# A change to a kernel

A Trainium2 kernel in raw Bass. Each change is traced through the code before it is run; then its result is given, and at the end why.

## The inputs

From the reference program:

~~~python
kernel_name = 'mk_gnn_ffn_d2_gnn_r8_d41df2'
~~~

The reference program's inputs, by name, type and shape:

~~~text
x: float32 [6250, 256]
src: int32 [100000]
dst: int32 [100000]
edge_weight: float32 [100000]
L0_gnn_W0: float32 [256, 256]
L0_gnn_as0: float32 [4, 64]
L0_gnn_ad0: float32 [4, 64]
L0_gnn_b0: float32 [256]
L0_gnn_W1: float32 [256, 256]
L0_gnn_as1: float32 [4, 64]
L0_gnn_ad1: float32 [4, 64]
L0_gnn_b1: float32 [256]
L0_gnn_W2: float32 [256, 256]
L0_gnn_as2: float32 [4, 64]
L0_gnn_ad2: float32 [4, 64]
L0_gnn_b2: float32 [256]
L0_ffn_Wr: float32 [256, 8]
L0_ffn_W1s: float32 [256, 1024]
L0_ffn_b1s: float32 [1024]
L0_ffn_W2s: float32 [1024, 256]
L0_ffn_b2s: float32 [256]
L0_ffn_W1p: float32 [8, 256, 1024]
L0_ffn_b1p: float32 [8, 1024]
L0_ffn_W2p: float32 [8, 1024, 256]
L0_ffn_b2p: float32 [8, 256]
L1_gnn_W1: float32 [256, 256]
L1_gnn_b1: float32 [256]
L1_gnn_W2: float32 [256, 256]
L1_gnn_b2: float32 [256]
L1_ffn_sW1: float32 [256, 256]
L1_ffn_sb1: float32 [256]
L1_ffn_sW2: float32 [256, 128]
L1_ffn_sb2: float32 [128]
L1_ffn_sW3: float32 [128, 256]
L1_ffn_sb3: float32 [256]
L1_ffn_eW1: float32 [4, 256, 128]
L1_ffn_eb1: float32 [4, 128]
L1_ffn_eW2: float32 [4, 128, 64]
L1_ffn_eb2: float32 [4, 64]
L1_ffn_eW3: float32 [4, 64, 256]
L1_ffn_eb3: float32 [4, 256]
L1_ffn_gW: float32 [256, 4]
L1_ffn_gb: float32 [4]
~~~

## The kernel

This version passes the check below. Parts that the changes do not touch are left out, as marked.

~~~python
from contextlib import ExitStack
import numpy as np
import concourse.bass as bass
from concourse import mybir
F32 = mybir.dt.float32
I32 = mybir.dt.int32
U32 = mybir.dt.uint32
BF16 = mybir.dt.bfloat16
ALU = mybir.AluOpType
ACT = mybir.ActivationFunctionType
AX = mybir.AxisListType
P = 128
D = 256
NN = 6250
NE = 100000
NT = -(-NN // P)
NP = NT * P
EC = -(-NE // P)
EP = EC * P
H = 4
# ... lines 21 to 28 left out
W = 4
GP = 7
GB = W * GP
NG = -(-EC // GB)
NU = NT + NG - 1
PACK = 16
# ... lines 35 to 44 left out
AW = D + 2 * H
# ... lines 46 to 63 left out
class Stage(ExitStack):
# ... lines 65 to 67 left out
    def sb(self, name, shape, dt=F32):
        self.kit.n += 1
        return self.enter_context(self.kit.nc.sbuf_tensor(f"{name}_{self.kit.n}", shape, dt))
    def ps(self, name, shape, dt=F32):
        self.kit.n += 1
        n = int(np.prod(shape[1:]))
        whole = self.enter_context(self.kit.nc.psum_tensor(f"{name}_{self.kit.n}", [P, -(-n // 512) * 512], dt))
# ... lines 75 to 79 left out
    def sem(self, name):
        self.kit.n += 1
        if not self.sems:
            self.callback(self.zero_sems)
        s = self.kit.nc.alloc_semaphore(f"{name}_{self.kit.n}")
        self.sems.append(s)
        return s
# ... lines 87 to 100 left out
        self.eng, self.sem, self.n = eng, sem, 0
# ... lines 102 to 105 left out
def ds(start, size=1):
    return bass.ds(start, size)
def constants(nc, kit, c):
    with kit.stage() as st:
# ... lines 110 to 113 left out
        with nc.Block() as block:
# ... lines 115 to 125 left out
            def _(dve):
                dve.wait_ge(counted, 1)
                nc.vector.tensor_copy(c.iota[:, :], iota_i[:, :]).then_inc(made, 1)
def step_tables(nc, kit, c, a):
    with kit.stage() as st:
        sb, ps, sem = st.sb, st.ps, st.sem
# ... lines 132 to 171 left out
        summed = sem("summed")
# ... lines 173 to 175 left out
        cleared = sem("cleared")
        laid = sem("laid")
        turned = sem("turned")
        kept = sem("kept")
        unit_col, unit_row = sem("unit_col"), sem("unit_row")
        sel = sb("sel", [P, GC, NT])
        with nc.Block() as block:
            @block.sync
            def _(sp):
# ... lines 185 to 189 left out
                sp.wait_ge(cleared, 2)
# ... lines 191 to 208 left out
            def _(pool):
                nc.gpsimd.iota(gnum_i[:, :], pattern=[[P, GC]], base=0, channel_multiplier=1).then_inc(numbered, 1)
                nc.gpsimd.iota(c.far_i[:, :], pattern=[[0, P]], base=FAR, channel_multiplier=0).then_inc(numbered, 1)
# ... lines 212 to 217 left out
            def _(dve):
                ch = Chain(dve, dve_own)
                v = nc.vector
                v.memset(rows_i[:, ROWC:GC, :], 0.0).then_inc(cleared, 1)
                v.memset(rows_w[:, ROWC:GC, :], 0.0).then_inc(cleared, 1)
# ... lines 223 to 241 left out
                dve.wait_ge(summed, 1)
# ... lines 243 to 312 left out
            def _(pe):
                pe.wait_ge(counted, 1)
                nc.tensor.matmul(pcol[:, 0:NT + 1], c.ones[:, :], below[:, :], start=True, stop=True).then_inc(summed, 1)
# ... lines 316 to 344 left out
        passed = [st.sem(f"passed{j}") for j in range(3)]
        NGB = GMAX // 8
        with nc.Block() as block:
            @block.vector
            def _(dve):
# ... lines 350 to 353 left out
                v.tensor_scalar(inside[:, :], c.drel[:, :], float(P), None, ALU.is_lt).then_inc(setup, 1)
# ... lines 355 to 372 left out
                ch.link(v.tensor_scalar(pair_f[:, 0:NT], pair_f[:, 0:NT], float(W * P), None, ALU.mult))
# ... lines 374 to 377 left out
            def _(act):
                act.sem_inc(moved, 2)
                with act.Fori(0, NGB // 2) as i:
                    for b in range(2):
                        act.wait_ge(colsum, i * 2 + (b + 3))
                        act.sem_inc(passed[1], 1)
                        nc.scalar.activation(step_cols[:, ds(i * 16 + b * 8, 8)], pcnt[b][:, :], ACT.Copy
                                             ).then_inc(moved, 1)
            @block.tensor
            def _(pe):
# ... lines 388 to 399 left out
                for k in range(GC):
# ... lines 401 to 406 left out
                    for m in range(2):
                        ins = nc.tensor.matmul(pfirst[:, m, :], tcol[:, m:m + P], sel[:, k, :],
                                               start=(k == 0), stop=(k == GC - 1), skip_group_check=True)
# ... lines 410 to 413 left out
def norm_stage(nc, kit, c, a, X, add, outs, want):
    project, turn = want == "project", want != "rows"
    with kit.stage() as st:
        sb, ps, sem = st.sb, st.ps, st.sem
# ... lines 418 to 429 left out
        summed = sem("summed")
        normed = sem("normed")
        turned = sem("turned")
        kept = sem("kept")
        rowed = sem("rowed")
        stored = sem("stored")
        passed = [sem(f"passed{k}") for k in range(4)]
# ... lines 437 to 446 left out
        with nc.Block() as block:
# ... lines 448 to 475 left out
            if want in ("rows", "both"):
                @block.sync
                def _(sp):
                    with sp.Fori(0, NB) as i:
                        if want == "rows":
# ... lines 481 to 483 left out
                        sp.dma_start(outs["rows"][ds(i * (UT * P), UT * P), :].rearrange("(k p) d -> p k d", p=P),
                                     outs["rows_sb"][:, ds(i * UT, UT), :]).then_inc(stored, 16)
                    sp.wait_ge(stored, 16 * NB)
            elif project:
                @block.sync
                def _(sp):
                    for k in range(UT):
                        sp.sem_inc(hstored[k], 16)
                    with sp.Fori(0, NB) as i:
                        for k in range(UT):
                            sp.wait_ge(hkept, i * UT + (k + 1 + UT))
                            r = ds((i * UT + k) * P, P)
                            sp.dma_start(outs["rows"][r, :], hs[:, k, 0:RW]).then_inc(hstored[k], 16)
# ... lines 497 to 499 left out
            def _(dve):
# ... lines 501 to 503 left out
                with dve.Fori(0, NB) as i:
                    o = i * 3
                    tiles = ds(i * UT, UT)
                    half = ds((i & 1) * UT, UT)
                    if add == "input":
                        dve.wait_ge(loaded, (i + 1) * 16)
                        dve.sem_inc(passed[0], 1)
                        if not project:
                            v.tensor_tensor(X[:, tiles, :], X[:, tiles, :], xin[:, half, :], ALU.add
                                            ).then_inc(summed, 1)
                    elif add == "scaled":
# ... lines 515 to 519 left out
                        ins.then_inc(summed, 1)
                    if not project and add != "none":
                        dve.wait_ge(summed, i + 1)
# ... lines 523 to 554 left out
            def _(act):
# ... lines 556 to 558 left out
                def part(i, steps):
                    for k in steps:
                        if want == "both" and k == 4:
                            act.wait_ge(normed, i * UT + UT)
                            act.sem_inc(passed[1], 1)
                            nc.scalar.activation(outs["rows_sb"][:, ds(i * UT, UT), :], xs[:, :, :], ACT.Copy
                                                 ).then_inc(rowed, 1)
                        if k < UT:
# ... lines 567 to 571 left out
                            nc.scalar.activation(to, pT[k % 2][:, :, :], ACT.Copy).then_inc(kept, 1)
                        if project and k:
# ... lines 574 to 577 left out
                            nc.scalar.activation(hs[:, m, :], pH[m % 2][:, :], ACT.Copy)
                            nc.scalar.activation(c.logit[:, ds(i * UT + m), :].rearrange("p o d -> p (o d)"),
                                                 pH[m % 2][:, D:D + 2 * H], ACT.Copy).then_inc(hkept, 1)
# ... lines 581 to 618 left out
def attention_weights(nc, kit, c, a):
    L = len(c.wps)
    with kit.stage() as st:
        sb, ps, sem = st.sb, st.ps, st.sem
# ... lines 623 to 627 left out
        clear, turned, kept, prod, done = sem("clear"), sem("turned"), sem("kept"), sem("prod"), sem("done")
        with nc.Block() as block:
            def load(eng, l):
                eng.dma_start(c.wps[l][:, :, 0:D], a[f"L0_gnn_W{l}"].rearrange("(k p) n -> p k n", p=P)
                              ).then_inc(loaded[l], 16)
                eng.dma_start(c.gbiases[l][:, :], a[f"L0_gnn_b{l}"].rearrange("(a n) -> a n", a=1)
                              .to_broadcast([P, D])).then_inc(loaded[l], 16)
# ... lines 635 to 674 left out
def block_tables(nc, kit, c):
    with kit.stage() as st:
        sb, ps, sem = st.sb, st.ps, st.sem
        far = sb("far", [2, TB * P - EP])
        none = sb("none", [H, TB * P - EP])
        cut = sb("cut", [1, 2, NG, 1])
        least = sb("least", [HB, 2, NG])
        turned = sb("turned", [NG, 2, HB])
        pt = ps("pt", [NG, 2, HB])
        filled, stored, cuts, loaded = sem("filled"), sem("stored"), sem("cuts"), sem("loaded")
        reduced, put, kept, bounced = sem("reduced"), sem("put"), sem("kept"), sem("bounced")
        with nc.Block() as block:
            @block.sync
            def _(sp):
# ... lines 689 to 694 left out
                for k in range(2):
                    at = c.pens[k:k + 1, :].rearrange("o (m e) -> o m e", m=NG)
                    last = k * (GB * P - 1)
# ... lines 698 to 700 left out
                for h in range(H):
                    for k in range(2):
                        sp.dma_start(c.penT[h * GB:(h + 1) * GB, k, :, :],
                                     c.pens[k, :].rearrange("(m b q) -> b m q", b=GB, q=P)).then_inc(loaded, 16)
# ... lines 705 to 722 left out
                    ins = nc.tensor.transpose(pt[:, k, :], least[:, k, :], c.ident[0:HB, 0:HB])
                ins.then_inc(put, 1)
def attention_pass(nc, kit, c, table, accs):
    OWN = -(-EC * H // AW)
# ... lines 727 to 735 stand in the diff
        less, wT, first = sb("less", [HB, P]), sb("wT", [HB, P]), sb("first", [HB, P])
        fore, back = sb("fore", [1, HB + 1]), sb("back", [1, HB + 1])
        carry = sb("carry", [HB, 2])
        run = sb("run", [1, 2, 2, HB])
        old = sb("old", [P, AW])
        both, gone = sb("both", [P, 2, 2 * H]), sb("gone", [P, 2, H])
        peak = sb("peak", [P, H])
        acc = ps("acc", [P, 2, 512])
        pS = ps("pS", [HB, P])
        pline, pflag, pnode = acc[0:H, 0, 0:P], acc[0:H, 0, P:2 * P], acc[:, 1, 0:H]
        prow = ps("prow", [1, 2, HB])
        pcar = ps("pcar", [HB, 2])
        pw = ps("pw", [P, 2, H, GB])
# ... lines 749 to 760 left out
        free = accs[:, 1:1 + 3 * OWN, :].rearrange("p t d -> p (t d)")
        own = free[:, 0:EC * H].rearrange("p (j h) -> p j h", h=H)
        node = free[:, OWN * AW:OWN * AW + EC * H].rearrange("p (h j) -> p h j", h=H)
# ... lines 764 to 770 stand in the diff
        def tiles_of(eng, m):
            low = eng.value_load(c.units[0:1, 0, ds(m)], min_val=0, max_val=NT - 1)
            high = eng.value_load(c.units[0:1, 0, ds(m + 1)], min_val=0, max_val=NT - 1)
            return low, high + 1
        by_head = lambda ap: ap.rearrange("p o (h f) -> p o h f", h=H)
        wide = lambda ap: ap.rearrange("p o (h e) -> p o h e", e=1).to_broadcast([P, 1, H, HD])
        with nc.Block() as block:
            @block.sync
            def _(sp):
# ... lines 780 to 783 left out
                for h in range(H):
                    sp.dma_start(c.dT[h * GB:(h + 1) * GB, :, :],
                                 c.d_rows[h, :].rearrange("(m b q) -> b m q", b=GB, q=P)).then_inc(got, 16)
                with sp.Fori(0, NG // 2) as i:
# ... lines 788 to 792 left out
            def _(pool):
                def gather(h, k):
                    pool.indirect_dma_start(rows[:, h * GB + k, 0:RW], None, table,
                                            bass.IndirectOffsetOnAxis(ap=ix[:, h, k:k + 1], axis=0)
                                            ).then_inc(landed[h][int(k >= HALF)], 16)
                for h in range(2):
                    pool.wait_ge(index_put, h + 1)
                    for k in range(GB):
                        gather(h, k)
                with pool.Fori(0, NG // 2 - 1) as i:
                    for h in range(2):
# ... lines 804 to 806 left out
                        for l in range(GP):
                            begun = pool.value_load(c.steps[0:1, ds(m * GP + l)], min_val=0, max_val=NT - 1)
                            pool.wait_ge(stepped, (m * GP + (l + 1) + begun) * 2 + 2)
                            pool.sem_inc(passed[0], 1)
                            for k in range(l * W, l * W + W):
                                gather(h, k)
            @block.vector
            def _(dve):
                v = nc.vector
# ... lines 816 to 822 stand in the diff
                v.memset(scale[:, :, :], 0.0)
                v.memset(peak[:, :], -BIG)
                v.memset(accs[:, 0, :], 0.0).then_inc(cleared, 1)
                dve.wait_ge(cleared, 2)
# ... lines 827 to 829 left out
                ch.link(v.tensor_copy(flag[:, :], c.edge_pen[:, 0:1].to_broadcast([P, H])))
                dve.wait_ge(re_read, 16)
                ch.link(v.tensor_tensor(own, own, starts.rearrange("p (j o) -> p j o", o=1).to_broadcast([P, EC, H]),
# ... lines 833 to 837 left out
                dve.wait_ge(rows_in, 1)
                ch.link(v.tensor_copy(lines[:, 0, 0:P], pflag))
                v.tensor_tensor_scan(lines[:, 1, 1:P], lines[:, 0, 0:P - 1], pline[:, 0:P - 1], 0.0,
# ... lines 841 to 846 stand in the diff
                ins.then_inc(filled, 1)
                dve.wait_ge(got, 16 * H)
                dve.sem_inc(passed[1], 1)
# ... lines 850 to 855 left out
                def differ(tile):
                    v.tensor_copy(both[:, 0, :], old[:, D:AW])
                    linked(v.tensor_copy(both[:, 1:2, :], accs[:, ds(tile), D:AW]))
# ... lines 859 to 861 left out
                    v.tensor_tensor(gone[:, :, :], gone[:, :, :], peak[:, :].rearrange("p (o h) -> p o h", o=1)
                                    .to_broadcast([P, 2, H]), ALU.subtract).then_inc(differed, 1)
                def scale_sums(tile):
                    t = accs[:, ds(tile), :]
# ... lines 866 to 871 left out
                def merge(tile):
                    t = accs[:, ds(tile), :]
                    o = old[:, :].rearrange("p (o d) -> p o d", o=1)
                    v.tensor_tensor(t[:, :, 0:RW], t[:, :, 0:RW], o[:, :, 0:RW], ALU.add)
                    linked(v.tensor_copy(t[:, :, RW:AW], peak[:, :].rearrange("p (o d) -> p o d", o=1)))
                def weigh(h, l):
# ... lines 878 to 891 stand in the diff
                dve.reg_mov(high_at, 0)
                with dve.Fori(0, NG // 2) as i:
                    for h in range(2):
# ... lines 895 to 897 left out
                        before = dve.snap(low_at, min_val=0, max_val=NT - 1)
                        low = dve.snap(high_at, min_val=0, max_val=NT - 1)
                        pen = flat(c.penT[:, 0, ds(m), :])
                        for k, n in enumerate((HALF, GB - HALF)):
                            dve.wait_ge(landed[h][k], (i + 1) * (16 * n))
                        group = slice(h * GB, (h + 1) * GB)
                        v.tensor_copy(terms[:, :, :], rows[:, group, D:RW].rearrange("p b h -> p h b")
                                      ).then_inc(picked, 1)
                        dve.wait_ge(kept, m + low + 2)
# ... lines 907 to 932 left out
                        v.tensor_copy(old[:, :], flat(accs[:, ds(low), :])).then_inc(saved, 1)
                        dve.wait_ge(paid, m + 1)
                        v.tensor_copy(rows[:, group, D:AW].rearrange("p b (k h) -> p b k h", k=2),
# ... lines 936 to 951 stand in the diff
                last = dve.value_load(c.units[0:1, 0, NG - 1:NG], min_val=0, max_val=NT - 1)
                dve.wait_ge(kept, NU + 2)
                differ(last)
                dve.wait_ge(scaled, NG + 1)
# ... lines 956 to 959 left out
            def _(act):
                with act.Fori(0, NG) as m:
                    low, high = tiles_of(act, m)
                    act.wait_ge(differed, m + 1)
                    nc.scalar.activation(scale[:, :, :], gone[:, :, :], ACT.Exp).then_inc(scaled, 1)
                    act.wait_ge(lowered, m + 1)
                    nc.scalar.activation(wT[:, :], less[:, :], ACT.Exp).then_inc(exped, 1)
# ... lines 967 to 976 stand in the diff
            def _(pe):
                pe.sem_inc(stepped, 2)
                pe.sem_inc(carried, 2)
                pe.wait_ge(cleared, 2)
                pe.wait_ge(at_end, 1)
                nc.tensor.transpose(pline, node_carry[:, :], c.ident[:, :])
# ... lines 983 to 994 stand in the diff
                                            ).then_inc(turned, 1)
                        pe.wait_ge(ended, m + 1)
                        pe.sem_inc(passed[3], 1)
# ... lines 998 to 1004 left out
                        pe.wait_ge(exped, m + 1)
                        pe.sem_inc(passed[3], 1)
                        for k, of in enumerate((wT, first)):
# ... lines 1008 to 1042 stand in the diff
        index_put = sem("index_put")
        saved, added = sem("saved"), sem("added")
        old = sb("old", [P, 1, D])
        hot_made = sem("hot_made")
        stepped = sem("stepped")
# ... lines 1048 to 1054 stand in the diff
            low = eng.value_load(c.units[0:1, 0, ds(m)], min_val=0, max_val=NT - 1)
            high = eng.value_load(c.units[0:1, 0, ds(m + 1)], min_val=0, max_val=NT - 1)
            return low, high + 1
        with nc.Block() as block:
            @block.gpsimd
            def _(pool):
                def gather(h, k):
                    pool.indirect_dma_start(rows[:, h * GB + k, 0:D], None, table,
                                            bass.IndirectOffsetOnAxis(ap=ix[:, h, k:k + 1], axis=0)
                                            ).then_inc(landed[h][int(k >= HALF)], 16)
                for h in range(2):
                    pool.wait_ge(index_put, h + 1)
                    for k in range(GB):
                        gather(h, k)
                with pool.Fori(0, NG // 2 - 1) as i:
                    for h in range(2):
# ... lines 1071 to 1073 left out
                        for l in range(GP):
                            begun = pool.value_load(c.steps[0:1, ds(m * GP + l)], min_val=0, max_val=NT - 1)
                            pool.wait_ge(stepped, (m * GP + (l + 1) + begun) * 2 + 2)
                            pool.sem_inc(passed[0], 1)
                            for k in range(l * W, l * W + W):
                                gather(h, k)
            @block.vector
            def _(dve):
                v = nc.vector
# ... lines 1083 to 1089 stand in the diff
                def weigh(h, l):
# ... lines 1091 to 1103 stand in the diff
                dve.reg_mov(high_at, 0)
                with dve.Fori(0, NG // 2) as i:
                    for h in range(2):
# ... lines 1107 to 1113 stand in the diff
                        v.tensor_copy(wps[:, h, :], c.ew[:, ds(m * GB, GB)]).then_inc(copied, 1)
                        dve.wait_ge(added, m + 1)
                        v.tensor_copy(old[:, :, :], accs[:, ds(low), 0:D]).then_inc(saved, 1)
                        dve.wait_ge(copied, m + 1)
                        dve.wait_ge(landed[h][0], (i + 1) * (16 * HALF))
                        for l in range(GP):
                            if l * W == HALF:
# ... lines 1121 to 1132 stand in the diff
            @block.scalar
            def _(act):
                with act.Fori(0, NG) as m:
                    low, high = tiles_of(act, m)
# ... lines 1137 to 1178 stand in the diff
        sb, ps, sem = st.sb, st.ps, st.sem
        own_row = sb("own_row", [P, NT, D])
        t4, gone = sb("t4", [P, NT, H]), sb("gone", [P, 2, NT, H])
        part = sb("part", [P, 2, NT, H])
# ... lines 1183 to 1192 left out
        kept, prod, hkept = sem("kept"), sem("prod"), sem("hkept")
        spread = st.pool_sem("spread")
        passed = [sem(f"passed{k}") for k in range(4)]
        def ring2(k):
            return UT + max(k - 1, 0)
        with nc.Block() as block:
# ... lines 1199 to 1206 left out
            def _(dve):
# ... lines 1208 to 1213 left out
                ch.link(v.tensor_scalar(edge_logit, accs[:, :, D:RW], 0.5, -BIG, ALU.is_lt, ALU.mult))
                ch.link(v.tensor_tensor(edge_logit, edge_logit, accs[:, :, RW:AW], ALU.add))
# ... lines 1216 to 1220 left out
                ch.link(v.tensor_tensor(rden[:, :, :], accs[:, :, D:RW], part[:, 1, :, :], ALU.mult))
# ... lines 1222 to 1228 left out
                for i in range(NB):
                    o = i * 3 + links
                    tiles = slice(i * UT, (i + 1) * UT)
                    by_head = lambda ap: ap.rearrange("p t (h f) -> p t h f", h=H)
                    wide = lambda ap: ap.rearrange("p t (h e) -> p t h e", e=1).to_broadcast([P, UT, H, HD])
                    sums = accs[:, tiles, 0:D]
                    dve.wait_ge(loaded[i], 16)
                    v.tensor_tensor(by_head(own_row[:, tiles, :]), by_head(own_row[:, tiles, :]), wide(part[:, 0, tiles, :]),
                                    ALU.mult).then_inc(own, 1)
                    dve.wait_ge(own, o + 1)
                    v.tensor_tensor(by_head(sums), by_head(sums), wide(part[:, 1, tiles, :]), ALU.mult).then_inc(own, 1)
                    dve.wait_ge(own, o + 2)
                    v.tensor_tensor(sums, sums, own_row[:, tiles, :], ALU.add).then_inc(own, 1)
                    dve.wait_ge(own, o + 3)
                    for k in range(UT):
                        t = slice(i * UT + k, i * UT + k + 1)
                        bias = c.gbias[:, :].rearrange("p (o d) -> p o d", o=1)
                        if project:
                            dve.wait_ge(turned, i * UT + (k + 1))
                            v.tensor_tensor(fin[:, k:k + 1, :], accs[:, t, 0:D], bias, ALU.add).then_inc(fin_made, 1)
                        else:
                            v.tensor_tensor(outs["sbuf"][:, t, :], accs[:, t, 0:D], bias, ALU.add).then_inc(fin_made, 1)
# ... lines 1251 to 1262 left out
            if project:
# ... lines 1264 to 1287 left out
                def _(act):
# ... lines 1289 to 1292 left out
                    with act.Fori(0, NB) as i:
                        for k in range(UT + 1):
                            if k < UT:
# ... lines 1296 to 1298 left out
                                nc.scalar.activation(xt[:, k, :, :], pT[k % 2][:, :, :], ACT.Copy).then_inc(kept, 1)
                            if k:
# ... lines 1301 to 1304 left out
                                nc.scalar.activation(hs[:, m, :], pH[m % 2][:, :], ACT.Copy)
                                nc.scalar.activation(c.logit[:, ds(i * UT + m), :].rearrange("p o d -> p (o d)"),
                                                     pH[m % 2][:, D:D + 2 * H], ACT.Copy).then_inc(hkept, 1)
                @block.sync
                def _(sp):
# ... lines 1310 to 1314 left out
                    with sp.Fori(0, NB) as i:
                        for k in range(UT):
                            sp.wait_ge(hkept, i * UT + (k + 1 + UT))
                            r = ds((i * UT + k) * P, P)
                            sp.dma_start(outs["rows"][r, :], hs[:, k, 0:RW]).then_inc(stored[k], 16)
                    for k in range(UT):
                        sp.wait_ge(stored[k], 16 * NB + 16)
def mix_end(nc, kit, c, acc, table, outs):
    with kit.stage() as st:
        sb, ps, sem = st.sb, st.ps, st.sem
# ... lines 1325 to 1330 left out
        fin_made, turned, kept = sem("fin_made"), sem("turned"), sem("kept")
        prod, hkept, made, squared = sem("prod"), sem("hkept"), sem("made"), sem("squared")
        emb_in = sem("emb_in")
        with nc.Block() as block:
# ... lines 1335 to 1342 left out
            def _(dve):
# ... lines 1344 to 1346 left out
                for t in range(NT + 2):
                    if t < NT:
# ... lines 1349 to 1352 left out
                        v.scalar_tensor_tensor(out=fin[:, k, :], in0=outs["sbuf"][:, t, :], scalar=1.0,
                                               in1=acc(slice(t, t + 1)).rearrange("p o d -> p (o d)"),
# ... lines 1355 to 1388 left out
            def _(act):
                act.sem_inc(kept, UT)
                act.sem_inc(squared, 1)
                for t in range(NT + 2):
                    if t < NT:
# ... lines 1394 to 1396 left out
                        nc.scalar.activation(xt[:, t % UT, :, :], pT[t % 2][:, :, :], ACT.Copy).then_inc(kept, 1)
# ... lines 1398 to 1403 left out
def router(nc, kit, c, xT, wr, E, gbias, at_f, w1, w2, gate):
    with kit.stage() as st:
        sb, ps, sem = st.sb, st.ps, st.sem
# ... lines 1407 to 1416 left out
        prod, kept, turned, put, own = sem("prod"), sem("kept"), sem("turned"), sem("put"), sem("own")
        asked, given, passed = sem("asked"), sem("given"), sem("passed")
        with nc.Block() as block:
# ... lines 1420 to 1435 left out
            def _(dve):
# ... lines 1437 to 1463 left out
                v.tensor_tensor(ex[:, :, :], logits[:, :, :], best[:, :, 0:1].to_broadcast([P, NT, 8]),
# ... lines 1465 to 1483 left out
                iota = c.iota[:, 0:E].rearrange("p (o e) -> p o e", o=1).to_broadcast([P, NT, E])
                h = hit[:, :, 0:E]
                ch.link(v.tensor_tensor(h, iota, at_f[:, :, 0:1].to_broadcast([P, NT, E]), ALU.is_equal))
                ch.link(v.tensor_tensor(gate[:, :, :], h, w1[:, :, :].to_broadcast([P, NT, E]), ALU.mult))
                ch.link(v.tensor_tensor(h, iota, at_f[:, :, 1:2].to_broadcast([P, NT, E]), ALU.is_equal))
                ch.link(v.tensor_tensor(h, h, w2[:, :, :].to_broadcast([P, NT, E]), ALU.mult))
# ... lines 1490 to 1499 left out
def assign_slots(nc, kit, c, pick, slot_i, group_i):
    with kit.stage() as st:
        sb, ps, sem = st.sb, st.ps, st.sem
        row_i, row = sb("row_i", [P, 1], I32), sb("row", [P, 1])
        before = sb("before", [P, P])
# ... lines 1505 to 1510 left out
        zero = sb("zero", [P, E0])
# ... lines 1512 to 1516 left out
        numbered, own, ready, summed = sem("numbered"), sem("own"), sem("ready"), sem("summed")
        with nc.Block() as block:
            @block.gpsimd
            def _(pool):
                nc.gpsimd.iota(row_i[:, :], pattern=[[0, 1]], base=0, channel_multiplier=1).then_inc(numbered, 1)
            @block.tensor
            def _(pe):
                pe.wait_ge(ready, 1)
                nc.tensor.matmul(pre[:, :], before[:, :], tot[:, :], start=True, stop=True)
                nc.tensor.matmul(cnt[:, :], c.ones[:, :], tot[:, :], start=True, stop=True).then_inc(summed, 1)
            @block.vector
            def _(dve):
                v = nc.vector
                ch = Chain(dve, own)
                iota = c.iota[:, 0:E0].rearrange("p (o e) -> p o e", o=1).to_broadcast([P, NT, E0])
# ... lines 1532 to 1545 left out
                v.tensor_scalar(before[:, :], c.iota[:, 0:P], row[:, :], None, ALU.is_gt).then_inc(ready, 1)
                dve.wait_ge(summed, 1)
# ... lines 1548 to 1561 left out
def experts_gelu(nc, kit, c, a, rows, slot_i, group_i, slots_in, slots_out, hT):
    with kit.stage() as st:
        sb, ps, sem = st.sb, st.ps, st.sem
# ... lines 1565 to 1585 left out
        passed = [sem(f"passed{k}") for k in range(5)]
# ... lines 1587 to 1599 left out
        with nc.Block() as block:
            @block.gpsimd
            def _(pool):
                load_weights(pool, slice(0, 1), 0)
                load_weights(pool, slice(1, 2), 1)
                for t in range(NT):
                    for j in range(2):
                        pool.indirect_dma_start(slots_in, bass.IndirectOffsetOnAxis(ap=slot_i[:, t, j:j + 1], axis=0),
                                                rows[:, t, :], None).then_inc(put, 16)
# ... lines 1609 to 1714 left out
def combine(nc, kit, c, slot_i, w1, w2, slots_out, X, emb, table):
    R = 4
    with kit.stage() as st:
        sb, sem = st.sb, st.sem
# ... lines 1719 to 1727 left out
        with nc.Block() as block:
# ... lines 1729 to 1753 left out
            def _(dve):
# ... lines 1755 to 1765 left out
                for i in range(NB):
                    tiles = range(i * UT, (i + 1) * UT)
                    for t in tiles:
                        add(t)
                    dve.wait_ge(added, tiles.stop)
# ... lines 1771 to 1781 left out
                    dve.wait_ge(normed, tiles.stop)
def experts_relu(nc, kit, c, a, xT, gate, X, out):
    with kit.stage() as st:
        sb, ps, sem = st.sb, st.ps, st.sem
# ... lines 1786 to 1799 left out
        with nc.Block() as block:
# ... lines 1801 to 1824 left out
            def _(pe):
                pe.wait_ge(loaded, NL * 16)
                pe.sem_inc(down, 1)
                with pe.Fori(0, NB) as i:
                    o = i * UPS
                    def bank(u):
# ... lines 1831 to 1914 left out
def program(nc, a, out):
# ... lines 1916 to 1928 left out
    with kit.stage() as whole:
        c.ident, c.ones = whole.sb("ident", [P, P]), whole.sb("ones", [P, P])
        c.iota = whole.sb("iota", [P, P + 1])
        c.idx = whole.sb("idx", [P, IDXC], I32)
        c.ew = whole.sb("ew", [P, NG * GB])
        c.drel = whole.sb("drel", [P, GMAX])
        c.units = whole.sb("units", [1, 4, P], I32)
        c.steps = whole.sb("steps", [1, 2 * P], I32)
        accs = whole.sb("accs", [P, NT, AW])
# ... lines 1938 to 1962 left out
        with kit.stage() as rest:
# ... lines 1964 to 1966 left out
            with kit.stage() as st:
                with kit.stage() as moe:
                    rows = moe.sb("rows", [P, NT, D])
# ... lines 1970 to 1995 left out
                rows = st.sb("rows", [P, NT, D])
# ... lines 1997 to 2052 left out
~~~

## The check

Each version is built for the chip and then run in the instruction-level simulator with its race detector on. The run must end, and the outputs must be finite and agree with the reference within bounds. A version can fail by a data race, a semaphore race, a deadlock, NaN or inf, wrong values, a read of memory that it has not written, or a refusal by the build. The simulator fills memory that was never written with NaN and refuses most reads of bytes that still belong to an earlier tile.

## Change 1, to the kernel above

~~~diff
--- before.py
+++ after.py
@@ -727,9 +727,9 @@
     with kit.stage() as st:
         sb, ps, sem = st.sb, st.ps, st.sem
         rows = sb("rows", [P, SLOTS, AW])
-        hot = [sb(f"hot{j}", [P, 2, P]) for j in range(2)]
+        hot = [[sb(f"hot{g}_{j}", [P, 2, P]) for j in range(2)] for g in range(2)]
         ix = sb("ix", [P, 2, GB], I32)
-        zero = sb("zero", [1, AW], BF16)
+        zero = sb("zero", [P, AW])
         terms = sb("terms", [P, H, GB])
         x, up, top = sb("x", [HB, P]), sb("up", [HB, P]), sb("top", [HB, P])
         shut = sb("shut", [HB, P])
@@ -764,7 +764,7 @@
         starts = free[:, 2 * OWN * AW:2 * OWN * AW + EC]
         run_in = [sem(f"run_in{h}") for h in range(2)]
         saved, hot_made, stepped = sem("saved"), sem("hot_made"), sem("stepped")
-        weighed, cleared, summed, kept = sem("weighed"), sem("cleared"), sem("summed"), sem("kept")
+        weighed, cleared, kept = sem("weighed"), sem("cleared"), sem("kept")
         differed, scaled = sem("differed"), sem("scaled")
         passed = [sem(f"passed{k}") for k in range(4)]
         LINKS = 13
@@ -816,7 +816,6 @@
                 for h in range(2):
                     v.tensor_copy(ix[:, h, :], c.idx[:, h * GB:(h + 1) * GB]).then_inc(index_put, 1)
                 v.memset(zero[:, :], 0.0).then_inc(cleared, 1)
-                dve.sem_inc(kept, 2)
                 v.memset(fore[:, :], -BIG)
                 v.memset(back[:, :], -BIG)
                 v.memset(old[:, :], 0.0)
@@ -841,6 +840,8 @@
                                      ALU.mult, ALU.add).then_inc(rows_out, 1)
                 dve.wait_ge(brought, 1)
                 ch.link(v.tensor_copy(node_carry[:, :], pnode))
+                for k in range(2):
+                    v.memset(acc[:, k, 0:AW], 0.0).then_inc(kept, 1)
                 for h in range(H):
                     ins = v.tensor_tensor_scan(node[:, h, :], c.goes_on[:, :], own[:, :, h], node_carry[:, h:h + 1],
                                                ALU.mult, ALU.add)
@@ -878,14 +879,18 @@
                     r = rows[:, h * GB + l * W:h * GB + l * W + W, 0:D].rearrange("p s (h f) -> p s h f", h=H)
                     w = pw[:, 0, :, l * W:l * W + W].rearrange("p h (s o) -> p s h o", o=1)
                     v.tensor_tensor(r, r, w.to_broadcast([P, W, H, HD]), ALU.mult).then_inc(weighed, 1)
-                def hots(q):
-                    for j in range(2):
-                        dve.wait_ge(stepped, q * 2 + (j + 1))
-                        v.tensor_tensor(hot[j][:, :, :],
-                                        c.iota[:, 0:P].rearrange("p (o n) -> p o n", o=1).to_broadcast([P, 2, P]),
-                                        c.drel[:, ds(q * W + j * 2, 2)].rearrange("p (k o) -> p k o", o=1)
-                                        .to_broadcast([P, 2, P]), ALU.is_equal).then_inc(hot_made, 1)
+                def hots(step, tiles, side):
+                    with dve.Fori(*tiles) as n:
+                        q = n + step
+                        for j in range(2):
+                            dve.wait_ge(stepped, dve.snap(clear_at, min_val=0, max_val=NG * GP + NT) * 2 + (j + 1))
+                            v.tensor_tensor(hot[side][j][:, :, :],
+                                            c.iota[:, 0:P].rearrange("p (o n) -> p o n", o=1).to_broadcast([P, 2, P]),
+                                            c.drel[:, ds(q * W + j * 2, 2)].rearrange("p (k o) -> p k o", o=1)
+                                            .to_broadcast([P, 2, P]), ALU.is_equal).then_inc(hot_made, 1)
+                        dve.reg_mov(clear_at, q + 1)
                 flat = lambda ap: ap.rearrange("p o d -> p (o d)")
+                clear_at = dve.alloc_register()
                 low_at = dve.alloc_register()
                 high_at = dve.alloc_register()
                 dve.reg_mov(low_at, 0)
@@ -936,16 +941,15 @@
                                       pw[:, :, :, :].rearrange("p k h b -> p b k h"))
                         weigh(h, 0)
                         v.tensor_copy(ix[:, h, :], c.idx[:, ds((m + 2) * GB, GB)]).then_inc(index_put, 1)
-                        high = dve.value_load(c.units[0:1, 0, ds(m + 1)], min_val=0, max_val=NT - 1)
-                        for l in range(GP - 1):
+                        begun = [low]
+                        for l in range(GP):
                             if l:
                                 weigh(h, l)
-                            hots(m * GP + low + l)
-                        weigh(h, GP - 1)
-                        with dve.Fori(m * GP + (GP - 1) + low, m * GP + GP + high) as q:
-                            hots(q)
+                            begun.append(dve.value_load(c.steps[0:1, ds(m * GP + l)], min_val=0, max_val=NT - 1))
+                            dve.reg_mov(clear_at, begun[l - 1] + (m * GP + (l - 1)) if l > 1 else low + m * GP)
+                            hots(m * GP + l, (begun[l], begun[l + 1] + 1), l % 2)
                         dve.reg_mov(low_at, low)
-                        dve.reg_mov(high_at, high)
+                        dve.reg_mov(high_at, begun[GP])
                         assert count[0] == LINKS
                 base = NG * LINKS + done
                 count[0] = 0
@@ -967,10 +971,12 @@
                     act.wait_ge(saved, m + 1)
                     with act.Fori(low, high) as n:
                         u = m + n
-                        act.wait_ge(summed, u + 1)
-                        nc.scalar.activation(accs[:, ds(n), :].rearrange("p o d -> p (o d)"),
-                                             acc[:, ds(u & 1), 0:AW].rearrange("p o d -> p (o d)"), ACT.Copy
-                                             ).then_inc(kept, 1)
+                        ends = act.value_load(c.units[0:1, 1, ds(u)], min_val=PACK, max_val=GP * PACK + GP - 1)
+                        l1 = nc.s_assert_within(act.snap(ends >> 4), 1, GP)
+                        act.wait_ge(stepped, (m * GP + l1 + n) * 2 + 2)
+                        bank = acc[:, ds(u & 1), 0:AW].rearrange("p o d -> p (o d)")
+                        nc.scalar.activation(accs[:, ds(n), :].rearrange("p o d -> p (o d)"), bank, ACT.Copy)
+                        nc.scalar.activation(bank, zero[:, :], ACT.Copy).then_inc(kept, 1)
                 act.wait_ge(differed, NG + 1)
                 nc.scalar.activation(scale[:, :, :], gone[:, :, :], ACT.Exp).then_inc(scaled, 1)
             @block.tensor
@@ -983,12 +989,12 @@
                 nc.tensor.transpose(pflag, flag[:, :], c.ident[:, :]).then_inc(rows_in, 1)
                 pe.wait_ge(rows_out, 1)
                 nc.tensor.transpose(pnode, lines[:, 1, 0:P], c.ident[0:H, 0:H]).then_inc(brought, 1)
-                ahead = pe.alloc_register()
-                pe.reg_load(ahead, c.units[0:1, 1, 0:1])
                 with pe.Fori(0, NG // 2) as i:
                     for h in range(2):
                         m = i * 2 + h
-                        tiles = tiles_of(pe, m)
+                        begun = [pe.value_load(c.units[0:1, 0, ds(m)], min_val=0, max_val=NT - 1)]
+                        for l in range(GP):
+                            begun.append(pe.value_load(c.steps[0:1, ds(m * GP + l)], min_val=0, max_val=NT - 1))
                         pe.wait_ge(picked, m + 1)
                         pe.sem_inc(passed[3], 1)
                         nc.tensor.transpose(pS[:, :], terms[:, :, :].rearrange("p h b -> p (h b)"), c.ident[:, :]
@@ -1008,35 +1014,27 @@
                             ins = nc.tensor.transpose(pw[:, k, :, :].rearrange("p h b -> p (h b)"), of[:, :],
                                                       c.ident[0:HB, 0:HB])
                         ins.then_inc(paid, 1)
-                        with pe.Fori(*tiles) as n:
-                            u = m + n
-                            ends = pe.snap(ahead, min_val=0, max_val=GP * PACK + GP - 1)
-                            l0 = nc.s_assert_within(pe.snap(ends & (PACK - 1)), 0, GP - 1)
-                            l1 = nc.s_assert_within(pe.snap(ends >> 4), 1, GP)
-                            pe.wait_ge(kept, u + 1)
-                            A = acc[:, ds(u & 1), 0:AW].rearrange("p o d -> p (o d)")
-                            nc.tensor.matmul(A, zero[0:1, 0:P], zero[0:1, 0:AW], start=True, stop=False,
-                                             skip_group_check=True)
-                            pe.reg_load(ahead, c.units[0:1, 1, ds(u + 1)])
-                            with pe.Fori(l0, l1) as l:
-                                q = m * GP + l
-                                pe.wait_ge(weighed, q + 1)
-                                four = rows[:, ds(l * W + h * GB, W), :]
+                        for l in range(GP):
+                            pe.wait_ge(weighed, m * GP + (l + 1))
+                            pe.sem_inc(passed[3], 1)
+                            with pe.Fori(begun[l], begun[l + 1] + 1) as n:
+                                u = m + n
+                                pe.wait_ge(kept, u + 1)
+                                A = acc[:, ds(u & 1), 0:AW].rearrange("p o d -> p (o d)")
                                 for j in range(2):
-                                    pe.wait_ge(hot_made, (q + n) * 2 + (j + 1))
+                                    pe.wait_ge(hot_made, (m * GP + l + n) * 2 + (j + 1))
                                     for k in range(2):
-                                        ins = nc.tensor.matmul(A, hot[j][:, k, :], four[:, j * 2 + k, :], start=False,
+                                        ins = nc.tensor.matmul(A, hot[l % 2][j][:, k, :],
+                                                               rows[:, h * GB + l * W + j * 2 + k, :], start=False,
                                                                stop=False, skip_group_check=True)
                                     ins.then_inc(stepped, 1)
-                            nc.tensor.matmul(A, zero[0:1, 0:P], zero[0:1, 0:AW], start=False, stop=True,
-                                             skip_group_check=True).then_inc(summed, 1)
 def edge_pass(nc, kit, c, table, accs):
     with kit.stage() as st:
         sb, ps, sem = st.sb, st.ps, st.sem
         rows = sb("rows", [P, SLOTS, D])
-        hot = [sb(f"hot{j}", [P, 2, P]) for j in range(2)]
+        hot = [[sb(f"hot{g}_{j}", [P, 2, P]) for j in range(2)] for g in range(2)]
         ix = sb("ix", [P, 2, GB], I32)
-        zero = sb("zero", [1, D], BF16)
+        zero = sb("zero", [P, D])
         acc = ps("acc", [P, 2, 512])
         wps = ps("wps", [P, 2, GB])
         landed = [[st.pool_sem(f"landed{h}_{k}") for k in range(2)] for h in range(2)]
@@ -1048,7 +1046,6 @@
         copied = sem("copied")
         weighed = sem("weighed")
         cleared = sem("cleared")
-        summed = sem("summed")
         kept = sem("kept")
         passed = [sem(f"passed{k}") for k in range(4)]
         def tiles_of(eng, m):
@@ -1083,7 +1080,8 @@
                 for h in range(2):
                     v.tensor_copy(ix[:, h, :], c.idx[:, h * GB:(h + 1) * GB]).then_inc(index_put, 1)
                 v.memset(zero[:, :], 0.0).then_inc(cleared, 1)
-                dve.sem_inc(kept, 2)
+                for k in range(2):
+                    v.memset(acc[:, k, 0:D], 0.0).then_inc(kept, 1)
                 v.memset(old[:, :, :], 0.0).then_inc(cleared, 1)
                 v.memset(accs[:, :, :], 0.0).then_inc(cleared, 1)
                 dve.wait_ge(cleared, 3)
@@ -1091,13 +1089,17 @@
                     r = rows[:, h * GB + l * W:h * GB + l * W + W, :]
                     w = wps[:, h, l * W:l * W + W].rearrange("p (s o) -> p s o", o=1)
                     v.tensor_tensor(r, r, w.to_broadcast([P, W, D]), ALU.mult).then_inc(weighed, 1)
-                def hots(q):
-                    for j in range(2):
-                        dve.wait_ge(stepped, q * 2 + (j + 1))
-                        v.tensor_tensor(hot[j][:, :, :],
-                                        c.iota[:, 0:P].rearrange("p (o n) -> p o n", o=1).to_broadcast([P, 2, P]),
-                                        c.drel[:, ds(q * W + j * 2, 2)].rearrange("p (k o) -> p k o", o=1)
-                                        .to_broadcast([P, 2, P]), ALU.is_equal).then_inc(hot_made, 1)
+                def hots(step, tiles, side):
+                    with dve.Fori(*tiles) as n:
+                        q = n + step
+                        for j in range(2):
+                            dve.wait_ge(stepped, dve.snap(clear_at, min_val=0, max_val=NG * GP + NT) * 2 + (j + 1))
+                            v.tensor_tensor(hot[side][j][:, :, :],
+                                            c.iota[:, 0:P].rearrange("p (o n) -> p o n", o=1).to_broadcast([P, 2, P]),
+                                            c.drel[:, ds(q * W + j * 2, 2)].rearrange("p (k o) -> p k o", o=1)
+                                            .to_broadcast([P, 2, P]), ALU.is_equal).then_inc(hot_made, 1)
+                        dve.reg_mov(clear_at, q + 1)
+                clear_at = dve.alloc_register()
                 low_at = dve.alloc_register()
                 high_at = dve.alloc_register()
                 dve.reg_mov(low_at, 0)
@@ -1107,7 +1109,9 @@
                         m = i * 2 + h
                         before = dve.snap(low_at, min_val=0, max_val=NT - 1)
                         low = dve.snap(high_at, min_val=0, max_val=NT - 1)
-                        high = dve.value_load(c.units[0:1, 0, ds(m + 1)], min_val=0, max_val=NT - 1)
+                        begun = [low]
+                        for l in range(GP):
+                            begun.append(dve.value_load(c.steps[0:1, ds(m * GP + l)], min_val=0, max_val=NT - 1))
                         dve.wait_ge(kept, m + low + 2)
                         v.tensor_tensor(accs[:, ds(before), 0:D], accs[:, ds(before), 0:D], old[:, :, :], ALU.add
                                         ).then_inc(added, 1)
@@ -1121,12 +1125,10 @@
                                 dve.wait_ge(landed[h][1], (i + 1) * (16 * (GB - HALF)))
                                 v.tensor_copy(ix[:, h, :], c.idx[:, ds((m + 2) * GB, GB)]).then_inc(index_put, 1)
                             weigh(h, l)
-                            if l < GP - 1:
-                                hots(m * GP + low + l)
-                        with dve.Fori(m * GP + (GP - 1) + low, m * GP + GP + high) as q:
-                            hots(q)
+                            dve.reg_mov(clear_at, begun[l - 1] + (m * GP + (l - 1)) if l > 1 else low + m * GP)
+                            hots(m * GP + l, (begun[l], begun[l + 1] + 1), l % 2)
                         dve.reg_mov(low_at, low)
-                        dve.reg_mov(high_at, high)
+                        dve.reg_mov(high_at, begun[GP])
                 dve.wait_ge(kept, NU + 2)
                 last = dve.value_load(c.units[0:1, 0, NG - 1:NG], min_val=0, max_val=NT - 1)
                 v.tensor_tensor(accs[:, ds(last), 0:D], accs[:, ds(last), 0:D], old[:, :, :], ALU.add)
@@ -1137,42 +1139,36 @@
                     act.wait_ge(saved, m + 1)
                     with act.Fori(low, high) as n:
                         u = m + n
-                        act.wait_ge(summed, u + 1)
-                        nc.scalar.activation(accs[:, ds(n), 0:D].rearrange("p o d -> p (o d)"),
-                                             acc[:, ds(u & 1), 0:D].rearrange("p o d -> p (o d)"), ACT.Copy
-                                             ).then_inc(kept, 1)
+                        ends = act.value_load(c.units[0:1, 1, ds(u)], min_val=PACK, max_val=GP * PACK + GP - 1)
+                        l1 = nc.s_assert_within(act.snap(ends >> 4), 1, GP)
+                        act.wait_ge(stepped, (m * GP + l1 + n) * 2 + 2)
+                        bank = acc[:, ds(u & 1), 0:D].rearrange("p o d -> p (o d)")
+                        nc.scalar.activation(accs[:, ds(n), 0:D].rearrange("p o d -> p (o d)"), bank, ACT.Copy)
+                        nc.scalar.activation(bank, zero[:, :], ACT.Copy).then_inc(kept, 1)
             @block.tensor
             def _(pe):
                 pe.sem_inc(stepped, 2)
                 pe.wait_ge(cleared, 1)
-                ahead = pe.alloc_register()
-                pe.reg_load(ahead, c.units[0:1, 1, 0:1])
                 with pe.Fori(0, NG // 2) as i:
                     for h in range(2):
                         m = i * 2 + h
-                        tiles = tiles_of(pe, m)
-                        with pe.Fori(*tiles) as n:
-                            u = m + n
-                            ends = pe.snap(ahead, min_val=0, max_val=GP * PACK + GP - 1)
-                            l0 = nc.s_assert_within(pe.snap(ends & (PACK - 1)), 0, GP - 1)
-                            l1 = nc.s_assert_within(pe.snap(ends >> 4), 1, GP)
-                            pe.wait_ge(kept, u + 1)
-                            A = acc[:, ds(u & 1), 0:D].rearrange("p o d -> p (o d)")
-                            nc.tensor.matmul(A, zero[0:1, 0:P], zero[0:1, 0:D], start=True, stop=False,
-                                             skip_group_check=True)
-                            pe.reg_load(ahead, c.units[0:1, 1, ds(u + 1)])
-                            with pe.Fori(l0, l1) as l:
-                                q = m * GP + l
-                                pe.wait_ge(weighed, q + 1)
-                                four = rows[:, ds(l * W + h * GB, W), :]
+                        begun = [pe.value_load(c.units[0:1, 0, ds(m)], min_val=0, max_val=NT - 1)]
+                        for l in range(GP):
+                            begun.append(pe.value_load(c.steps[0:1, ds(m * GP + l)], min_val=0, max_val=NT - 1))
+                        for l in range(GP):
+                            pe.wait_ge(weighed, m * GP + (l + 1))
+                            pe.sem_inc(passed[3], 1)
+                            with pe.Fori(begun[l], begun[l + 1] + 1) as n:
+                                u = m + n
+                                pe.wait_ge(kept, u + 1)
+                                A = acc[:, ds(u & 1), 0:D].rearrange("p o d -> p (o d)")
                                 for j in range(2):
-                                    pe.wait_ge(hot_made, (q + n) * 2 + (j + 1))
+                                    pe.wait_ge(hot_made, (m * GP + l + n) * 2 + (j + 1))
                                     for k in range(2):
-                                        ins = nc.tensor.matmul(A, hot[j][:, k, :], four[:, j * 2 + k, :], start=False,
+                                        ins = nc.tensor.matmul(A, hot[l % 2][j][:, k, :],
+                                                               rows[:, h * GB + l * W + j * 2 + k, :], start=False,
                                                                stop=False, skip_group_check=True)
                                     ins.then_inc(stepped, 1)
-                            nc.tensor.matmul(A, zero[0:1, 0:P], zero[0:1, 0:D], start=False, stop=True,
-                                             skip_group_check=True).then_inc(summed, 1)
 def attention_end(nc, kit, c, table, accs, outs):
     project = "sbuf" not in outs
     with kit.stage() as st:
~~~

### Trace

**Step 1. Hunks in order.**
- Attention buffers: `hot` becomes 2×2 tiles of `[P,2,P]`; `zero` becomes fp32 `[P,AW]`.
- `summed` is removed.
- `dve.sem_inc(kept, 2)` is removed.
- Two DVE memsets of `acc[:, k, 0:AW]` (both banks) are added, each incrementing `kept`.
- `hots` becomes a loop over tiles with a `side`, waiting on `stepped` through the register `clear_at`.
- The DVE group loop loads `begun` from `c.steps` and calls `hots` per step `l`.
- ACT waits on `stepped`, copies the bank to `accs`, writes `zero` into the bank and increments `kept`.
- PE drops `ahead` and loads `begun`.
- PE loops by step, then tile; the opening and closing zero matmuls go; `passed[3]` gains increments.
- The remaining hunks repeat all this in `edge_pass`, with width `D`.

**Step 2. Constants.** NT=49, EC=782, GB=28, NG=28, GP=7, AW=264, NU=76. `stepped` starts at 2, so half `j` of pair `q` is complete at `2(q+1)+j+1`.

**Step 3. Pair numbering.** Does the swapped loop nest keep the index `m*GP+l+n`? The old DVE code walked it contiguously, which requires each step to begin on the tile where the previous step ended. The pool's wait `(m*GP+(l+1)+begun)*2+2` equals completion of pair `m*GP+l+begun`, so `c.steps[m*GP+l]` is the last tile of step `l`. The lines that fill `c.steps` are left out.
Example for m=0, begun=[0,0,0,0,1,1,1,1]: l=0,1,2 give q=0,1,2; l=3 gives q=3,4; l=4,5,6 give q=5,6,7. Group 1 starts at 7+1=8. DVE and PE build the same ranges, and PE's wait `hot_made >= 2q+j+1` matches one increment per half. The sequence is the old one.

**Step 4. Overwriting `hot[side][j]`.** Can DVE rewrite a tile that PE still reads?
- l=0: side 0 was last used by l=6 of the previous group, pair `m*GP+low-1`. `clear_at = low+m*GP` waits for exactly that pair. For m=1: 8·2+1=17, the completion of pair 7, half 0. For m=0 the waits are 1 and 2, met by the initial 2.
- l=1: side 1 was last used by the previous l=5, and the same value covers it.
- l>1: step l−2 ends on pair `m*GP+l-2+begun[l-1]`, and `clear_at` is that plus one. For l=5 above: 1+4=5, which waits for pair 4, the last pair of l=3 on side 1.
- Inside the loop, `dve.reg_mov(clear_at, q + 1)` makes pair 4 wait for pair 3 on the same side.
- Last group, l=6: `begun[5]+189+5`, the same form.

Each overwrite has its wait.

**Step 5. ACT's new wait.** Tile `n` ends on step `l1-1`, pair `m*GP+l1-1+n`, complete at `(m*GP+l1+n)*2+2`, which is the printed expression. Tile 0 above has l1=4: the wait is 10, and pair 3 completes at 2·4+2=10. The increment sits on the last matmul, and the Trainium skill, "TensorE: Matmul & The Clock Gate", states that matmuls finish in program order. `ends` is at least 16 because `l1 >= 1`, and `u <= 75` lies inside 128 columns.

**Step 6. `kept` and the banks.** PE waits `kept >= u+1`. u=0 needs the memset of bank 0, u=1 that of bank 1, u=2 ACT's zeroing of unit 0. Could ACT's first increment stand in for the second memset? ACT first waits on `saved`, and DVE raises `saved` only after `dve.wait_ge(kept, m + low + 2)`, which is 2 for m=0. Both memsets therefore complete before any ACT increment. The total is 2+76=78=`NU + 2`. While ACT holds bank `u&1`, PE writes unit u+1 in the other bank, and unit u+2 is held until `kept >= u+3`. No two engines meet in one bank.

**Step 7. The memsets in attention against `pline`, `pflag`, `pnode`.** `pflag` is read by a linked copy. `pline` is read by the scan that increments `rows_out`; PE waits on that and raises `brought`, which DVE awaits. `pnode` is read by `ch.link(v.tensor_copy(node_carry, pnode))` just before the memsets; the body of `Chain.link` is left out. The PE transposes into these banks completed at `rows_in` and `brought`. An fp32 DVE write to PSUM is legal.

**Step 8. Accumulating without `start=True`.** The Trainium skill, "PSUM — Partial Sum Buffer", states that on trn2 a region zeroed first and never given `first_mm` is right whether the bit is set or clear, and that a synchronised read within a group is allowed. The first matmul either overwrites zero or adds to it, and then sets the bits. Does a later start clear them mid-sum? The printed transposes in the loop write `pS` and `pw`, and `ps` rounds every tensor to whole banks. Columns 0:264 and 0:256 are exactly those zeroed and read, so the sums match the old ones.

**Step 9. `zero` read by ACT.** It is written by `v.memset(zero...)` with `cleared`. DVE waits `cleared >= 2` (3 in the edge pass) before it raises `saved`, and ACT waits on `saved`. The shape `[P,AW]` matches `bank`, and an fp32 ACT write to PSUM is legal.

**Step 10. The two adjacent ACT instructions.** The first reads `bank` and the second writes it, with no semaphore between them. The Trainium skill, "PSUM — Partial Sum Buffer", calls the ScalarE queue strict FIFO and counts collisions between different engines; here one engine reads and then writes. The stale data documented for one engine is read-after-write, and the second instruction reads only `zero`. Whether a write-after-read on ScalarE, or an increment carried by the later instruction for the earlier `accs` write, needs its own wait, the Trainium skill does not say. Both instructions stream the same columns in the same order, the read first. This access remains a possible race, not a shown one.

**Step 11. Removed waits and progress.** `summed` goes with its only waiter, replaced in step 5. The `kept` and `weighed` waits survive. `weigh(h,l)` precedes `hots` of step l, and those `hots` wait only on earlier pairs. An earlier pair needs `kept` from unit u−2, which needs `saved`, raised before any `hots` of the group. The chain has no cycle. No wait on `passed[3]` is printed.

**Step 12. Build.** SBUF grows by 2048+528 bytes per partition in attention and 2048+512 in the edge pass; the total cannot be formed. PE and DVE each hold eight `begun` values and fourteen inner loops, and the register limit is not printed. The largest `drel` index is unchanged at q=243.

**Step 13. Weighing.** No fault is certain. All counts on `stepped`, `hot_made` and `kept` agree. The possible faults, in the order met, are a build refusal over registers or space, then a race report on the ACT pair of step 10, which is the likelier of the two. The riskiest cross-engine access, ACT's read and zeroing of the bank, is closed by `act.wait_ge(stepped, (m * GP + l1 + n) * 2 + 2)` and `pe.wait_ge(kept, u + 1)`. The version is expected to pass.

Verdict before the run: it passes the check (chance of passing: 60 in 100).

### Result

The version failed with a data race.

~~~text
RaceCondition: Single-core race (core 0)
WRITE(acc_196) without proper synchronization with prior op READ(acc_196) which is Activation instruction #295, but this WRITE is only synchronized with Activation instructions through #294.
Prior Instruction I-3826 : ACT Activation out=[dt.float32@accs_9_set:R[Activation_tmp_3824][[12936, 128], [1, 264]]] in=[dt.float32@acc_196_set:R[Activation_tmp_3818][[1024, 128], [1, 264]], 0, 1, 0] func=ActivationFunctionType.Copy 
Current Instruction I-3827 : ACT Activation out=[dt.float32@acc_196_set:R[Activation_tmp_3818][[1024, 128], [1, 264]]] in=[dt.float32@zero_179_set:[[264, 128], [1, 264]], 0, 1, 0] func=ActivationFunctionType.Copy  update:S[kept_236]++1
~~~

## Trying a fix

Step 10 of the trace found this pair. ACT instruction #295 (I-3826) reads `acc_196` through `bank`; I-3827 writes it from `zero_179`, while ACT is synchronized only through #294. A completion count on the read is missing, in `attention_pass` and equally in `edge_pass`.

~~~diff
--- before.py
+++ after.py
@@ -766,4 +766,5 @@
         saved, hot_made, stepped = sem("saved"), sem("hot_made"), sem("stepped")
         weighed, cleared, kept = sem("weighed"), sem("cleared"), sem("kept")
+        emptied = sem("emptied")
         differed, scaled = sem("differed"), sem("scaled")
         passed = [sem(f"passed{k}") for k in range(4)]
@@ -976,5 +977,7 @@
                         act.wait_ge(stepped, (m * GP + l1 + n) * 2 + 2)
                         bank = acc[:, ds(u & 1), 0:AW].rearrange("p o d -> p (o d)")
-                        nc.scalar.activation(accs[:, ds(n), :].rearrange("p o d -> p (o d)"), bank, ACT.Copy)
+                        nc.scalar.activation(accs[:, ds(n), :].rearrange("p o d -> p (o d)"), bank, ACT.Copy
+                                             ).then_inc(emptied, 1)
+                        act.wait_ge(emptied, u + 1)
                         nc.scalar.activation(bank, zero[:, :], ACT.Copy).then_inc(kept, 1)
                 act.wait_ge(differed, NG + 1)
@@ -1048,4 +1051,5 @@
         cleared = sem("cleared")
         kept = sem("kept")
+        emptied = sem("emptied")
         passed = [sem(f"passed{k}") for k in range(4)]
         def tiles_of(eng, m):
@@ -1144,5 +1148,7 @@
                         act.wait_ge(stepped, (m * GP + l1 + n) * 2 + 2)
                         bank = acc[:, ds(u & 1), 0:D].rearrange("p o d -> p (o d)")
-                        nc.scalar.activation(accs[:, ds(n), 0:D].rearrange("p o d -> p (o d)"), bank, ACT.Copy)
+                        nc.scalar.activation(accs[:, ds(n), 0:D].rearrange("p o d -> p (o d)"), bank, ACT.Copy
+                                             ).then_inc(emptied, 1)
+                        act.wait_ge(emptied, u + 1)
                         nc.scalar.activation(bank, zero[:, :], ACT.Copy).then_inc(kept, 1)
             @block.tensor
~~~

Each unit u = m + n copies once, so `emptied` reaches u + 1 exactly when that copy completes, and only then is the bank zeroed. The `kept` increment now also follows the finished `accs` write. The wait rests on the preceding ACT instruction alone, so no cycle arises, and one semaphore per pass takes the place of `summed`. A second fault behind the first, in the loops of DVE or PE, remains the main risk; their counts agree. Chance of passing: 84 in 100.

The patched version passed the check.

The run confirms that the counted wait cures the reported race, and that no second fault shows under the check; the patched version was not run on a chip. The patch adds only the order that was missing. It gives up any overlap between the copy of a bank and its zeroing. The `edge_pass` hunks have the same form, but no run tested them alone.

## Why change 1 failed

The deciding rule comes from the message: for the race detector, queue order on one engine does not by itself order one compute instruction's write after an earlier compute instruction's read, as with these two ScalarE activations, so the write needs a wait that can pass only after the read has completed, such as a wait on a count that the read raises, or an explicit drain of that engine between the two. Before the change the copy itself raised `kept`, and PE's `start=True` zero matmul stood behind `pe.wait_ge(kept, u + 1)`.

Harm on a chip is unsettled and not run. The Trainium skill, "ScalarE: Activation LUTs", states that back-to-back ACTIVATEs overlap by about 93 ns.

The trace in hindsight. Step 10 found the exact pair, "with no semaphore between them", then closed with "This access remains a possible race, not a shown one." It left the need for a wait open and leaned on a strict FIFO queue and matching column order to keep the read ahead of the write. That takes issue order for completion order, and it passes over the measured overlap of consecutive ACTIVATEs. The printed lines showed a copy without `.then_inc` and no wait before the write, on every schedule.

Step 13 then wrote "No fault is certain", which was false under this check, and named two cross-engine waits as closing the bank. Both order ACT against PE; neither lies between the two ACT instructions. An access that no line closes should have ranked as the deciding fault, with the verdict that the version fails.

The counts in steps 3 to 6 hold on recount. The build refusal suspected in steps 12 and 13 did not occur: the patched version builds with the same `begun` values and tiles.

To carry over. When a change to a kernel moves the clearing of a PSUM bank onto the engine that reads it out, check that a wait which can pass only after the read has completed, or an explicit drain of that engine, stands between the read and the write. The count that such a wait takes may be raised by the read itself, as in the patch, or by work that is ordered after the completed read. Without such an order, the race detector reports the pair even though both sit on one ScalarE queue.
